# Branch structure of the TensorE tile loop in both aggregation passes

A Trainium2 kernel in raw Bass, reviewed for correctness before it was run.

## The reference

~~~python
import numpy as np
import jax
import jax.numpy as jnp
def _softmax(x, axis=-1):
    return jax.nn.softmax(x, axis=axis)
def _gelu(x):
    return jax.nn.gelu(x, approximate=True)
def _silu(x):
    return jax.nn.silu(x)
def _sigmoid(x):
    return jax.nn.sigmoid(x)
def _layernorm(x, axis=-1, eps=1e-05):
    m = jnp.mean(x, axis=axis, keepdims=True)
    v = jnp.var(x, axis=axis, keepdims=True)
    return (x - m) / jnp.sqrt(v + eps)
def _scatter_add(tgt, idx, src, axis=0):
    return tgt.at[idx].add(src)
def _segment_sum(src, seg, n):
    return jax.ops.segment_sum(src, seg, n)
kernel_name = 'mk_gnn_ffn_d1_gnn_r16_c94e8f'
def setup_inputs(seed: int=0):
    np.random.seed(seed)
    _w = jnp.asarray
    def _rec_inputs():
        import jax
        import jax.numpy as jnp
        _gk = jax.random.key(seed)
        x = -0.000364 + 1 * jax.random.normal(jax.random.fold_in(_gk, 1), (3125, 768), jnp.float32)
        src = jax.random.randint(jax.random.fold_in(_gk, 2), (50000,), 0, 3125, jnp.int32)
        dst = jax.random.randint(jax.random.fold_in(_gk, 3), (50000,), 0, 3125, jnp.int32)
        _o = jnp.argsort(dst, stable=True)
        src = src[_o]
        dst = dst[_o]
        return (x, src, dst)
    x, src, dst = _rec_inputs()
    def _L0_gnn_setup():
        import jax, jax.numpy as jnp
        import numpy as np
        N = 1250
        E_RAND = 20000
        NEG_SLOPE = 0.2
        def gat_layer(x, W, a_src, a_dst, bias, src, dst, heads, out_c, concat):
            n = x.shape[0]
            h = (x @ W).reshape(n, heads, out_c)
            al_s = jnp.einsum('nhc,hc->nh', h, a_src)
            al_d = jnp.einsum('nhc,hc->nh', h, a_dst)
            e = jax.nn.leaky_relu(al_s[src] + al_d[dst], NEG_SLOPE)
            m = jax.ops.segment_max(e, dst, num_segments=n)
            ex = jnp.exp(e - m[dst])
            z = jax.ops.segment_sum(ex, dst, num_segments=n)
            alpha = ex / (z[dst] + 1e-16)
            msg = h[src] * alpha[:, :, None]
            out = jax.ops.segment_sum(msg, dst, num_segments=n)
            out = out.reshape(n, heads * out_c) if concat else out.mean(axis=1)
            return out + bias
        key = jax.random.key(seed)
        ks = jax.random.split(key, 10)
        x = jax.random.normal(ks[0], (N, 768), dtype=jnp.float32)
        src = jax.random.randint(ks[1], (E_RAND,), 0, N)
        dst = jax.random.randint(ks[2], (E_RAND,), 0, N)
        loop = jnp.arange(N)
        edge_index = jnp.stack([jnp.concatenate([src, loop]), jnp.concatenate([dst, loop])])
        s = 1.0 / np.sqrt(768.0)
        W1 = jax.random.normal(ks[3], (768, 768), dtype=jnp.float32) * s
        a_src1 = jax.random.normal(ks[4], (8, 96), dtype=jnp.float32) * 0.1
        a_dst1 = jax.random.normal(ks[5], (8, 96), dtype=jnp.float32) * 0.1
        b1 = jnp.zeros((768,), dtype=jnp.float32)
        W2 = jax.random.normal(ks[6], (768, 768), dtype=jnp.float32) * s
        a_src2 = jax.random.normal(ks[7], (1, 768), dtype=jnp.float32) * 0.1
        a_dst2 = jax.random.normal(ks[8], (1, 768), dtype=jnp.float32) * 0.1
        b2 = jnp.zeros((768,), dtype=jnp.float32)
        return {'x': x, 'edge_index': edge_index, 'W1': W1, 'a_src1': a_src1, 'a_dst1': a_dst1, 'b1': b1, 'W2': W2, 'a_src2': a_src2, 'a_dst2': a_dst2, 'b2': b2}
    _L0_gnn_all = _L0_gnn_setup()
    _L0_gnn_in = {k: v for k, v in _L0_gnn_all.items() if k in ('W1', 'a_src1', 'a_dst1', 'b1', 'W2', 'a_src2', 'a_dst2', 'b2')}
    del _L0_gnn_all
    def _L0_ffn_setup():
        import jax, jax.numpy as jnp
        import numpy as np
        B, T, C, H, E, TOPK, DR = (2, 128, 768, 192, 8, 2, 24)
        def _normalize(v, axis=-1, eps=1e-12):
            return v / jnp.maximum(jnp.linalg.norm(v, axis=axis, keepdims=True), eps)
        key = jax.random.key(seed)
        ks = jax.random.split(key, 16)
        std = 0.02
        n = lambda k, shape, s=std: (s * jax.random.normal(k, shape)).astype(jnp.float32)
        emb = jax.random.normal(ks[3], (E, DR), dtype=jnp.float32)
        emb = emb / (jnp.linalg.norm(emb, axis=-1, keepdims=True) + 1e-08)
        return {'x': jax.random.normal(ks[0], (B, T, C), dtype=jnp.float32), 'router_w': n(ks[1], (E, C)), 'probe_w': n(ks[2], (DR, C)), 'router_emb': emb, 'fatigue': jnp.zeros((E,), jnp.float32), 'energy': jnp.ones((E,), jnp.float32), 'w_fast1': n(ks[4], (E, C, H)), 'w_slow1': n(ks[5], (E, C, H)), 'h_fast1': n(ks[6], (E, C, H), 0.005), 'm_gate1': jax.random.uniform(ks[7], (E,), dtype=jnp.float32), 'b1': jnp.zeros((E, H), jnp.float32), 'w_fast2': n(ks[8], (E, H, C)), 'w_slow2': n(ks[9], (E, H, C)), 'h_fast2': n(ks[10], (E, H, C), 0.005), 'm_gate2': jax.random.uniform(ks[11], (E,), dtype=jnp.float32), 'b2': jnp.zeros((E, C), jnp.float32)}
    _L0_ffn_all = _L0_ffn_setup()
    _L0_ffn_in = {k: v for k, v in _L0_ffn_all.items() if k in ('router_w', 'probe_w', 'router_emb', 'fatigue', 'energy', 'w_fast1', 'w_slow1', 'h_fast1', 'm_gate1', 'b1', 'w_fast2', 'w_slow2', 'h_fast2', 'm_gate2', 'b2')}
    del _L0_ffn_all
    return {'x': x, 'src': src, 'dst': dst, 'L0_gnn_W1': _L0_gnn_in['W1'], 'L0_gnn_a_src1': _L0_gnn_in['a_src1'], 'L0_gnn_a_dst1': _L0_gnn_in['a_dst1'], 'L0_gnn_b1': _L0_gnn_in['b1'], 'L0_gnn_W2': _L0_gnn_in['W2'], 'L0_gnn_a_src2': _L0_gnn_in['a_src2'], 'L0_gnn_a_dst2': _L0_gnn_in['a_dst2'], 'L0_gnn_b2': _L0_gnn_in['b2'], 'L0_ffn_router_w': _L0_ffn_in['router_w'], 'L0_ffn_probe_w': _L0_ffn_in['probe_w'], 'L0_ffn_router_emb': _L0_ffn_in['router_emb'], 'L0_ffn_fatigue': _L0_ffn_in['fatigue'], 'L0_ffn_energy': _L0_ffn_in['energy'], 'L0_ffn_w_fast1': _L0_ffn_in['w_fast1'], 'L0_ffn_w_slow1': _L0_ffn_in['w_slow1'], 'L0_ffn_h_fast1': _L0_ffn_in['h_fast1'], 'L0_ffn_m_gate1': _L0_ffn_in['m_gate1'], 'L0_ffn_b1': _L0_ffn_in['b1'], 'L0_ffn_w_fast2': _L0_ffn_in['w_fast2'], 'L0_ffn_w_slow2': _L0_ffn_in['w_slow2'], 'L0_ffn_h_fast2': _L0_ffn_in['h_fast2'], 'L0_ffn_m_gate2': _L0_ffn_in['m_gate2'], 'L0_ffn_b2': _L0_ffn_in['b2']}
def reference(x, src, dst, L0_gnn_W1, L0_gnn_a_src1, L0_gnn_a_dst1, L0_gnn_b1, L0_gnn_W2, L0_gnn_a_src2, L0_gnn_a_dst2, L0_gnn_b2, L0_ffn_router_w, L0_ffn_probe_w, L0_ffn_router_emb, L0_ffn_fatigue, L0_ffn_energy, L0_ffn_w_fast1, L0_ffn_w_slow1, L0_ffn_h_fast1, L0_ffn_m_gate1, L0_ffn_b1, L0_ffn_w_fast2, L0_ffn_w_slow2, L0_ffn_h_fast2, L0_ffn_m_gate2, L0_ffn_b2):
    import jax
    import jax.numpy as jnp
    def _L0_gnn_ref(x, edge_index, W1, a_src1, a_dst1, b1, W2, a_src2, a_dst2, b2):
        import jax, jax.numpy as jnp
        import numpy as np
        N = 1250
        E_RAND = 20000
        NEG_SLOPE = 0.2
        def gat_layer(x, W, a_src, a_dst, bias, src, dst, heads, out_c, concat):
            n = x.shape[0]
            h = (x @ W).reshape(n, heads, out_c)
            al_s = jnp.einsum('nhc,hc->nh', h, a_src)
            al_d = jnp.einsum('nhc,hc->nh', h, a_dst)
            e = jax.nn.leaky_relu(al_s[src] + al_d[dst], NEG_SLOPE)
            m = jax.ops.segment_max(e, dst, num_segments=n)
            ex = jnp.exp(e - m[dst])
            z = jax.ops.segment_sum(ex, dst, num_segments=n)
            alpha = ex / (z[dst] + 1e-16)
            msg = h[src] * alpha[:, :, None]
            out = jax.ops.segment_sum(msg, dst, num_segments=n)
            out = out.reshape(n, heads * out_c) if concat else out.mean(axis=1)
            return out + bias
        src, dst = (edge_index[0], edge_index[1])
        h = gat_layer(x, W1, a_src1, a_dst1, b1, src, dst, heads=8, out_c=96, concat=True)
        h = jax.nn.elu(h)
        out = gat_layer(h, W2, a_src2, a_dst2, b2, src, dst, heads=1, out_c=768, concat=False)
        return out
    def _L0_ffn_ref(x, router_w, probe_w, router_emb, fatigue, energy, w_fast1, w_slow1, h_fast1, m_gate1, b1, w_fast2, w_slow2, h_fast2, m_gate2, b2):
        import jax, jax.numpy as jnp
        import numpy as np
        B, T, C, H, E, TOPK, DR = (2, 128, 768, 192, 8, 2, 24)
        def _normalize(v, axis=-1, eps=1e-12):
            return v / jnp.maximum(jnp.linalg.norm(v, axis=axis, keepdims=True), eps)
        Bd, Td, Cd = x.shape
        logits = jnp.einsum('btc,ec->bte', x, router_w)
        tok_proxy = x.mean(axis=-1, keepdims=True)
        router_gain = jnp.linalg.norm(router_emb, axis=-1)
        base_bias = 0.02 * tok_proxy
        gain_bias = 0.02 * tok_proxy * router_gain
        tok_unit = _normalize(jnp.einsum('btc,dc->btd', x, probe_w))
        align_bias = 0.02 * jnp.einsum('btd,ed->bte', tok_unit, _normalize(router_emb))
        logits = logits + base_bias + gain_bias + align_bias + 0.1 * energy - 0.1 * fatigue
        g, idx = jax.lax.top_k(logits, TOPK)
        gates = jax.nn.softmax(g, axis=-1)
        N = Bd * Td
        gates_full = jnp.zeros((N, E), x.dtype).at[jnp.arange(N)[:, None], idx.reshape(N, TOPK)].set(gates.reshape(N, TOPK))
        flat_x = x.reshape(N, Cd)
        def body(acc, p):
            wf1, ws1, hf1, mg1, bb1, wf2, ws2, hf2, mg2, bb2, ge = p
            W1 = wf1 + mg1 * ws1 + hf1
            h = jnp.square(jnp.maximum(flat_x @ W1 + bb1, 0.0))
            W2 = wf2 + mg2 * ws2 + hf2
            y = h @ W2 + bb2
            return (acc + ge[:, None] * y, None)
        out, _ = jax.lax.scan(body, jnp.zeros((N, Cd), x.dtype), (w_fast1, w_slow1, h_fast1, m_gate1, b1, w_fast2, w_slow2, h_fast2, m_gate2, b2, gates_full.T))
        return out.reshape(Bd, Td, Cd)
    edge_index = jnp.stack([src, dst])
    x = x + _L0_gnn_ref(_layernorm(x, axis=-1), edge_index, L0_gnn_W1, L0_gnn_a_src1, L0_gnn_a_dst1, L0_gnn_b1, L0_gnn_W2, L0_gnn_a_src2, L0_gnn_a_dst2, L0_gnn_b2)
    x = x + _L0_ffn_ref(_layernorm(x, axis=-1)[None], L0_ffn_router_w, L0_ffn_probe_w, L0_ffn_router_emb, L0_ffn_fatigue, L0_ffn_energy, L0_ffn_w_fast1, L0_ffn_w_slow1, L0_ffn_h_fast1, L0_ffn_m_gate1, L0_ffn_b1, L0_ffn_w_fast2, L0_ffn_w_slow2, L0_ffn_h_fast2, L0_ffn_m_gate2, L0_ffn_b2)[0]
    return x
_drawn_inputs = setup_inputs
def setup_inputs(seed=0):
    import zlib
    import numpy as np
    out = dict(_drawn_inputs(seed))
    spreads = {'L0_gnn_b1': (0.0, 0.1),
     'L0_gnn_b2': (0.0, 0.1),
     'L0_ffn_fatigue': (0.0, 0.49),
     'L0_ffn_energy': (1.0, 0.555),
     'L0_ffn_b1': (0.0, 0.382),
     'L0_ffn_b2': (0.0, 0.1)}
    factors = {'L0_gnn_a_dst2': 2.677, 'L0_ffn_probe_w': 6.951, 'L0_ffn_router_emb': 7.343}
    for name, (base, spread) in spreads.items():
        noise = np.random.default_rng([zlib.crc32(name.encode()), seed]).standard_normal(out[name].shape)
        drawn = base * np.exp(spread * noise) if base else spread * noise
        out[name] = jnp.asarray(drawn.astype(out[name].dtype))
    for name, factor in factors.items():
        out[name] = (out[name] * factor).astype(out[name].dtype)
    return out
~~~

## The kernel before

This version passed the check below.

Parts that the change does not touch are left out, as marked.

~~~python
import concourse.bass as bass
from concourse import mybir
from contextlib import ExitStack
P = 128
N, C, E = 3125, 768, 50000
NB = -(-N // P)
NP = NB * P
KC = C // P
NT = 392
EP = NT * P
RING = 14
UN = 14
BATCH = 7
AHEAD = 4
WIN = 64
WIN_BITS = 6
GUESS = 0x5f3759df
NW = NP // WIN
WPB = P // WIN
TURNS = NT // UN
PICKS = 6
LOOKS = 3
PER = PICKS // LOOKS
GATHERS = UN - PICKS
GT = 8
GROUPS = NT // GT
GPB = 4
LOOK_BLOCKS = GROUPS // GPB
FB = LOOK_BLOCKS + 5
GF = 4
FIRST_GROUPS = (LOOK_BLOCKS + 3) * GPB
LOOKED = FIRST_GROUPS * GF
PACE = 8
SCORES_FROM = 5
QUOTA = 3
ROW_GROUPS = ((0, 4), (4, 4), (8, 4), (12, 4), (16, 4), (20, 2), (22, 2), (24, 1))
LO = 2 * GPB
# ... lines 38 to 40 left out
US = 7
SCAN_AT = 8
STORES_BEFORE1 = 10
EARLY = 8
OPEN_AT1 = 15
HEADS = (8, 1)
ROW = 776
HALF = ROW // 2
HC = ROW // 8
CHUNK = C // 2
ZC = 8
NE, HID, DR = 8, 192, 24
EH = NE * HID
W1_UNITS = EH * KC // C
UNITS = W1_UNITS + 2 * NE
LATE = UNITS - EARLY
SB = 5
XB = 4
RB = 7
PLACES = 4
TOP = 2
HB = HID - P
TILES = (TOP * NP + NE * (P - 1)) // P
TU = 3
RW = NE + DR + NE + 1
NEG = -1e30
SLOPE = 0.2
LN_EPS = 1e-5
f32, i32, u32, u16, bf16 = mybir.dt.float32, mybir.dt.int32, mybir.dt.uint32, mybir.dt.uint16, mybir.dt.bfloat16
ALU = mybir.AluOpType
ACT = mybir.ActivationFunctionType
AX = mybir.AxisListType.X
# ... lines 73 to 88 left out
def gnn_ffn(nc, io, out):
    with ExitStack() as ctx:
        def sb(name, shape, dt=f32):
            return ctx.enter_context(nc.sbuf_tensor(name, shape, dt))
        part_sems, parts_run = [], [0]
        ids = sorted(nc.free_semaphores)
        def sem(name):
            half = len(ids) // 2
            assert len(part_sems) < half
            part_sems.append(nc.alloc_semaphore(name=name, num=ids[parts_run[0] % 2 * half + len(part_sems)]))
# ... lines 99 to 104 left out
        def dram(name, shape):
            return nc.dram_tensor(name, shape, f32).ap()
        score_tab = dram("score_tab", (NP, HEADS[0]))
        lo_rows = nc.dram_tensor("lo_rows", (EP,), bf16).ap()
# ... lines 109 to 133 left out
        def agg_part(n):
            agg_at[0] += n
            assert agg_at[0] <= 2 * ROW + 6 * C
            return work[:, agg_at[0] - n:agg_at[0]]
        onehot = agg_part(UN * WIN).rearrange("p (a n) -> p a n", a=UN)
        next_x = [agg_part(WIN) for _ in range(2)]
        zeros = agg_part(CHUNK + ZC)
# ... lines 141 to 146 left out
        ident = sb("ident", [P, P])
        bit_value = sb("bit_value", [1, UN])
        src_p = sb("src_p", [P, NT], i32)
        src_t = sb("src_t", [P, NT], i32)
# ... lines 151 to 173 left out
        acc = ctx.enter_context(nc.psum_tensor("acc", [P, 4, 512], f32))
        tps = ctx.enter_context(nc.psum_tensor("tps", [P, 2, 512], f32))
        mps = ctx.enter_context(nc.psum_tensor("mps", [P, 2, 512], f32))
# ... lines 177 to 216 left out
        def attention_weights(st, l, k, j, w, vec, prod):
            H = HEADS[l]
# ... lines 219 to 225 left out
        KEPT = at[0]
        assert KEPT + 2 * C <= spare.shape[1]
        def setup():
            misc, made = sem("setup_in"), sem("setup_pool")
            with nc.Block() as block:
# ... lines 231 to 236 left out
                def _(pool):
                    st = Steps(pool, made)
                    nc.gpsimd.iota(iota_f[:, :], pattern=[[1, P]], base=0, channel_multiplier=0,
                                   allow_small_or_imprecise_dtypes=True)
                    for k in range(UN):
                        nc.gpsimd.memset(bit_value[:, k:k + 1], float(1 << k))
                    st.step(nc.gpsimd.memset(ident[:, :], 0.0))
                    nc.gpsimd.affine_select(out=ident[:, :], in_=ident[:, :], compare_op=ALU.not_equal, fill=1.0,
                                            base=0, pattern=[[-1, P]], channel_multiplier=1)
        def features():
            H = HEADS[0]
            L = "_f0"
# ... lines 249 to 265 left out
            LP = NT // 4
# ... lines 267 to 292 left out
            with nc.Block() as block:
# ... lines 294 to 348 left out
                def _(dve):
                    st = Steps(dve, chain_v)
                    V = nc.vector
# ... lines 352 to 372 left out
                    def openings():
# ... lines 374 to 383 left out
                        V.tensor_scalar(below, below, pcol, None, ALU.is_lt)
                        st.step(V.tensor_tensor(more.rearrange("a (t k) -> a t k", k=UN), more.rearrange("a (t k) -> a t k", k=UN),
                                                bit_value[:, :].unsqueeze(1).to_broadcast([1, TURNS, UN]), ALU.mult))
                        V.tensor_reduce(before, below, AX, ALU.add)
                        st.step(V.tensor_reduce(row_scan[0:1, 0, 0:TURNS], more.rearrange("a (t k) -> a t k", k=UN), AX, ALU.add))
                        V.tensor_scalar(win_dst, pcol, float(WIN), None, ALU.mult)
                        V.tensor_copy(open_bits[:, :], row_scan[0:1, 0, 0:TURNS])
# ... lines 391 to 561 left out
        def features_next():
            H = HEADS[0]
            L = "_f1"
# ... lines 565 to 582 left out
            with nc.Block() as block:
# ... lines 584 to 614 left out
                def _(dve):
                    st = Steps(dve, chain_v)
                    V = nc.vector
# ... lines 618 to 706 left out
        def products_scores_first():
            H = HEADS[0]
            L = "_p"
# ... lines 710 to 722 left out
            EW = NT * 8
# ... lines 724 to 728 left out
            W = H * NB
# ... lines 730 to 736 left out
            R = NT // 4
# ... lines 738 to 740 left out
            with nc.Block() as block:
# ... lines 742 to 851 left out
                def _(act):
# ... lines 853 to 873 left out
                    def picks(first):
                        for half in range(0, GPB, 2):
                            for turn in range(half, half + 2):
                                G = first + turn
# ... lines 878 to 881 left out
                            for turn in range(half, half + 2):
                                G = first + turn
# ... lines 884 to 909 left out
                def _(dve):
                    st = Steps(dve, chain_v)
                    V = nc.vector
# ... lines 913 to 982 left out
        def products_scores():
            L = "_q"
# ... lines 985 to 1016 left out
            R = NT // 4
            rows = spot_r(4 * P).rearrange("p (c n) -> p c n", c=4)
            look = (tps, mps)
            with nc.Block() as block:
# ... lines 1021 to 1196 left out
                def _(dve):
                    st = Steps(dve, chain_v)
                    V = nc.vector
# ... lines 1200 to 1261 left out
        def aggregate():
            H = HEADS[0]
            L = "_a0"
# ... lines 1265 to 1269 left out
            ex = values(1, H)
            ex_ps = [mps[:, h, 0:UN * H].rearrange("p (t h) -> p t h", h=H) for h in range(2)]
            iota_ps = tps[:, 1, 0:WIN]
            rows = msg_rows + [edges[:, j * ROW:(j + 1) * ROW] for j in range(RING - len(msg_rows))]
            hot_x = hot_open.rearrange("p (b n) -> p b n", b=NW)
            with nc.Block() as block:
                @block.gpsimd
                def _(pool):
                    nc.gpsimd.memset(zeros, 0.0).then_inc(zero_set, 1)
                    for t in range(NT):
                        k = t % UN
                        if t >= UN:
                            pool.wait_ge(tile_mm, t - UN + 2)
                        pool.indirect_dma_start(rows[k], None, feat_tab[0],
                                                bass.IndirectOffsetOnAxis(ap=src_t[:, t:t + 1], axis=0)).then_inc(row_in[k], 16)
                @block.vector
                def _(dve):
                    V = nc.vector
                    near = iota_ps.unsqueeze(1)
                    def hots(i, j):
                        first = i * UN + j * BATCH
                        if i > 0:
                            dve.wait_ge(batch_mm, i * 2 + j)
                        V.tensor_tensor(onehot[:, j * BATCH:(j + 1) * BATCH, :], near.to_broadcast([P, BATCH, WIN]),
                                        dst_rel[:, first:first + BATCH].unsqueeze(2).to_broadcast([P, BATCH, WIN]),
                                        ALU.is_equal).then_inc(hot_ready, 1)
                    def weights(i):
                        if i >= 2:
                            dve.wait_ge(msg_ready, (i - 1) * UN)
                        V.tensor_copy(ex_ps[i % 2], ex[:, i * UN:(i + 1) * UN, :]).then_inc(ex_set, 1)
                    def messages(i, j):
                        if j == 0:
                            dve.wait_ge(ex_set, i + 2)
                        for k in range(j * BATCH, (j + 1) * BATCH):
                            dve.wait_ge(row_in[k], i * 16 + 16)
                            r3 = rows[k].rearrange("p (h c) -> p h c", h=H)
                            V.tensor_tensor(r3, r3, ex_ps[i % 2][:, k, :].unsqueeze(2).to_broadcast([P, H, HC]),
                                            ALU.mult).then_inc(msg_ready, 1)
                    V.tensor_copy(iota_ps, iota_f[:, 0:WIN]).then_inc(ex_set, 1)
                    dve.wait_ge(ex_set, 1)
                    hots(0, 0)
                    hots(0, 1)
                    weights(0)
                    V.tensor_tensor(hot_x, near.to_broadcast([P, NW, WIN]),
                                    dst_open[:, :].unsqueeze(2).to_broadcast([P, NW, WIN]), ALU.is_equal).then_inc(table_ready, 1)
                    for i in range(TURNS):
                        for j in range(2):
                            if i > 0:
                                hots(i, j)
                            if j == 1 and i < TURNS - 1:
                                weights(i + 1)
                            messages(i, j)
                @block.tensor
                def _(pe):
                    def sums(hot, k, bank, start):
                        row = rows[k]
                        for c in range(WPB):
                            m = nc.tensor.matmul(acc[c * WIN:(c + 1) * WIN, bank, 0:HALF], hot, row[:, c * HALF:(c + 1) * HALF],
                                                 start=start, stop=True, skip_group_check=True)
                            if c == 0 and not start and k % BATCH == 0:
                                m.then_inc(batch_mm, 1)
                        return m
                    def added(i, k, bank):
                        if k % BATCH == 0:
                            pe.wait_ge(hot_ready, i * 2 + (k // BATCH + 1))
                        pe.wait_ge(msg_ready, i * UN + (k + 1))
                        sums(onehot[:, k, :], k, bank, False).then_inc(tile_mm, 1)
                    def opened(b, k, bank):
                        pe.wait_ge(open_ready, b)
                        pe.wait_ge(flushed, b)
                        sums(next_x[bank], k, bank, True).then_inc(open_mm, 1)
                    pe.wait_ge(zero_set, 1)
                    for c in range(WPB):
                        m = nc.tensor.matmul(acc[c * WIN:(c + 1) * WIN, 0, 0:HALF], zeros[:, 0:WIN], zeros[:, 0:HALF], start=True, stop=True,
                                             skip_group_check=True)
                    m.then_inc(open_mm, 1)
                    bits_reg = [pe.alloc_register("bits0")]
                    regs = [pe.alloc_register(f"open0_{j}") for j in range(3)]
                    bank_reg = pe.alloc_register("bank0")
                    pe.reg_mov(bank_reg, 0)
                    def single(i, k, b0, b1):
                        bank = pe.snap(bank_reg, min_val=0, max_val=1)
                        with pe.If(bank > 0):
                            added(i, k, 1)
                        with pe.Else():
                            added(i, k, 0)
                        with pe.If(b1 > b0):
                            with pe.Fori(b0 + 1, b1 + 1) as b:
                                pe.reg_mov(bank_reg, b & 1)
                                bank = pe.snap(bank_reg, min_val=0, max_val=1)
                                with pe.If(bank > 0):
                                    opened(b, k, 1)
                                with pe.Else():
                                    opened(b, k, 0)
                    with pe.Fori(0, TURNS) as i:
                        pe.load(bits_reg, open_bits[0:1, ds(i, 1)])
                        bits = pe.snap(bits_reg[0], min_val=0, max_val=(1 << UN) - 1)
                        for k in range(0, UN, 2):
                            with pe.If((bits & (3 << k)) > 0):
                                pe.load(regs, pair_ends[0:1, ds(i * (UN * 4) + k * 4, 3)])
                                b0, b1, b2 = [pe.snap(r, min_val=0, max_val=NW - 1) for r in regs]
                                single(i, k, b0, b1)
                                single(i, k + 1, b1, b2)
                            with pe.Else():
                                bank = pe.snap(bank_reg, min_val=0, max_val=1)
                                with pe.If(bank > 0):
                                    added(i, k, 1)
                                    added(i, k + 1, 1)
                                with pe.Else():
                                    added(i, k, 0)
                                    added(i, k + 1, 0)
                    nc.tensor.matmul(tps[0:32, 0, 0:1], iota_f[:, 0:32], iota_f[:, 0:1], start=True, stop=True,
                                     skip_group_check=True).then_inc(open_mm, 1)
                @block.scalar
                def _(act):
                    def next_hot(q):
                        if q < NW:
                            if q >= 3:
                                act.wait_ge(open_mm, q - 1)
                            nc.scalar.activation(next_x[q % 2], hot_open[:, q * WIN:(q + 1) * WIN], ACT.Copy).then_inc(open_ready, 1)
                    act.sem_inc(flushed, 1)
                    act.wait_ge(table_ready, 1)
                    next_hot(1)
                    next_hot(2)
                    for b in range(NB):
                        if b >= 2:
                            act.wait_ge(st_out[b % 2], b // 2 * 16)
                        for w in range(WPB):
                            q = b * WPB + w
                            act.wait_ge(open_mm, q + 2)
                            for c in range(WPB):
                                ins = nc.scalar.activation(raw[b % 2][w * WIN:(w + 1) * WIN, c * HALF:(c + 1) * HALF],
                                                           acc[c * WIN:(c + 1) * WIN, q % 2, 0:HALF], ACT.Copy)
                            ins.then_inc(flushed, 1)
                            next_hot(q + 3)
                        act.wait_ge(flushed, (b + 1) * WPB + 1)
                        act.dma_start(agg_raw[b * P:(b + 1) * P, :], raw[b % 2]).then_inc(st_out[b % 2], 16)
                    for j in range(2):
                        act.wait_ge(st_out[j], 16 * ((NB + 1 - j) // 2))
        def aggregate_rows():
            L = "_a1"
            row_in = [sem(f"row_in{k}" + L) for k in range(RING)]
            hot_ready, open_ready, tile_mm, open_mm, ones_set, table_ready = (
                sem(n + L) for n in ("hot_ready", "open_hot", "tile_mm", "open_mm", "ones", "tile_table"))
            flushed, zero_set, batch_mm, apart = (sem(n + L) for n in ("flushed", "zero_set", "batch_mm", "apart"))
            chain_v, bias_in, norm_ready = (sem(n + L) for n in ("dve", "bias_in", "norm_ready"))
            x_in = [sem(f"x_in{j}" + L) for j in range(XB)]
            norm_st, out_st = sem("norm_st" + L), [sem(f"out_st{j}" + L) for j in range(2)]
            x_used, row_ready, xT_ps, xT_ready, lg_ps, lg_ready = (
                sem(n + L) for n in ("x_used", "row", "xT_ps", "xT_ready", "lg_ps", "lg_ready"))
            const_in, emb_ready, k_ps, k_ready = (sem(n + L) for n in ("const_in", "emb_ready", "k_ps", "k_ready"))
            guess = open_tile[:, :]
            neg_dst, neg_ex = big[:, 0:NT], big[:, NT:2 * NT]
            gaps = [big[:, 2 * NT + j * BATCH * WIN:2 * NT + (j + 1) * BATCH * WIN].rearrange("p (t n) -> p t n", t=BATCH)
                    for j in range(2)]
            bias_ps, row_ps = acc[:, 2:4, 0:C // 2], mps[:, :, 0:C // 2]
            at = [0]
            def spot(n):
                at[0] += n
                assert at[0] <= edges.shape[1]
                return edges[:, at[0] - n:at[0]]
            ex, bias = spot(NT), spot(C)
            xs = [spot(C) for _ in range(XB)]
            part = spot(1)
            rows = msg_rows + [spot(ROW) for _ in range(RING - len(msg_rows))]
            assert at[0] <= 2 * NT * 8
            at[0] = 2 * NT * 8
            emb_all, emb_tmp, emb8, probe, embT, fat, sq8 = (spot(n) for n in (NE * DR, NE * DR, DR, C, NE, NE, DR))
            v9, half9 = spot(NE + 1), spot(NE + 1)
            guess9 = spot(NE + 1).bitcast(i32)
            emb_ps, probe_ps = mps[:, 0, 3 * P:3 * P + NE], mps[:, 1, 3 * P:3 * P + KC * NE]
            nr, xT_flat = spare[:, KEPT:KEPT + C], spare[:, KEPT + C:KEPT + 2 * C]
            xTs = xT_flat.rearrange("p (k n) -> p k n", k=KC)
            lg_place = tps[:, 0, 3 * P:3 * P + RW]
            with nc.Block() as block:
                @block.gpsimd
                def _(pool):
                    nc.gpsimd.memset(zeros, 0.0).then_inc(zero_set, 1)
                    pool.wait_ge(ones_set, 1)
                    for t in range(NT):
                        k = t % UN
                        if t >= UN:
                            pool.wait_ge(tile_mm, t - UN + 2)
                        pool.indirect_dma_start(rows[k][:, 0:C], None, feat_tab[1],
                                                bass.IndirectOffsetOnAxis(ap=src_t[:, t:t + 1], axis=0)).then_inc(row_in[k], 16)
                @block.sync
                def _(sp):
                    sp.dma_start(bias, io["b2g"].partition_broadcast(P)).then_inc(bias_in, 16)
                    def load(b):
                        if b >= XB:
                            sp.wait_ge(x_used, b - XB + 1)
                        sp.dma_start(xs[b % XB], io["x"][b * P:(b + 1) * P, :]).then_inc(x_in[b % XB], 16)
                    for dst, src in ((emb_all, io["emb"].rearrange("a b -> (a b)").partition_broadcast(P)),
                                     (emb8[0:NE, :], io["emb"]), (probe[0:DR, :], io["probe_w"]),
                                     (fat, io["fatigue"].partition_broadcast(P)), (const8, io["energy"].partition_broadcast(P)),
                                     (rw[:, :, 0:NE + DR], io["route_wT"].rearrange("(k p) n -> p k n", p=P))):
# ... lines 1466 to 1483 left out
                def _(dve):
                    V = nc.vector
# ... lines 1486 to 1569 left out
                        y = guess.bitcast(f32)
                        for _ in range(3):
                            st.step(V.scalar_tensor_tensor(part, y, v, y, ALU.mult, ALU.mult))
                            st.step(V.tensor_scalar(part, part, -0.5, 1.5, ALU.mult, ALU.add))
                            st.step(V.tensor_tensor(y, y, part, ALU.mult))
                        dve.wait_ge(xT_ps, b + 1)
                        if b > 0:
                            dve.wait_ge(norm_st, 16 * b)
                        V.tensor_scalar(nr, r[:, 0:C], s[:, 0:1], y, ALU.subtract, ALU.mult).then_inc(norm_ready, 2)
                        if b > 1:
                            logits_out(b - 2)
                    constants()
                    for b in range(NB):
                        summed(b)
                    turned(NB - 1)
                    logits_out(NB - 2)
                    logits_out(NB - 1)
                @block.tensor
                def _(pe):
                    def sums(hot, k, bank, start):
                        row = rows[k]
                        for c in range(WPB):
                            n = CHUNK + ZC if c == WPB - 1 else CHUNK
                            m = nc.tensor.matmul(acc[c * WIN:(c + 1) * WIN, bank, 0:n], hot, row[:, c * CHUNK:c * CHUNK + n],
                                                 start=start, stop=True, skip_group_check=True)
                            if c == 0 and not start and k % BATCH == 0:
                                m.then_inc(batch_mm, 1)
                        return m
                    pe.wait_ge(zero_set, 1)
                    for c in range(WPB):
                        m = nc.tensor.matmul(acc[c * WIN:(c + 1) * WIN, 0, 0:CHUNK + ZC], zeros[:, 0:WIN], zeros, start=True, stop=True,
                                             skip_group_check=True)
                    m.then_inc(open_mm, 1)
                    pe.wait_ge(emb_ready, 1)
                    nc.tensor.transpose(emb_ps[0:DR, :], emb8[0:NE, :], ident[0:NE, 0:NE]).then_inc(k_ps, 1)
                    pe.wait_ge(emb_ready, 2)
                    for k in range(KC):
                        m = nc.tensor.matmul(probe_ps[:, k * NE:(k + 1) * NE], probe[0:DR, k * P:(k + 1) * P], embT[0:DR, :],
                                             start=True, stop=True)
                    m.then_inc(k_ps, 1)
                    pe.wait_ge(k_ready, 1)
                    def router(q):
                        pe.wait_ge(xT_ready, q)
                        pe.wait_ge(lg_ready, q)
                        for k in range(KC):
                            m = nc.tensor.matmul(lg_place, xTs[:, k, :], rw[:, k, :], start=(k == 0), stop=(k == KC - 1))
                        m.then_inc(lg_ps, 1)
                    def transposes(q):
                        pe.wait_ge(norm_ready, q)
                        for k in range(KC):
                            m = nc.tensor.transpose(tps[:, k // 3, (k % 3) * P:(k % 3 + 1) * P], nr[:, k * P:(k + 1) * P], ident[:, :])
                        m.then_inc(xT_ps, 1)
                    bits_reg = [pe.alloc_register("bits1")]
                    regs = [pe.alloc_register(f"open1_{j}") for j in range(3)]
                    bank_reg = pe.alloc_register("bank1")
                    pe.reg_mov(bank_reg, 0)
                    def added(i, k, bank):
                        if k % BATCH == 0:
                            pe.wait_ge(hot_ready, i * 2 + (k // BATCH + 1))
                        pe.wait_ge(row_in[k], i * 16 + 16)
                        sums(onehot[:, k, :], k, bank, False).then_inc(tile_mm, 1)
                    def opened(b, k, bank):
                        pe.wait_ge(open_ready, b)
                        pe.wait_ge(flushed, b)
                        sums(next_x[bank], k, bank, True).then_inc(open_mm, 1)
                        if bank == 0:
                            router(b)
                            transposes(b)
                    def single(i, k, b0, b1):
                        bank = pe.snap(bank_reg, min_val=0, max_val=1)
                        with pe.If(bank > 0):
                            added(i, k, 1)
                        with pe.Else():
                            added(i, k, 0)
                        with pe.If(b1 > b0):
                            with pe.Fori(b0 + 1, b1 + 1) as b:
                                pe.reg_mov(bank_reg, b & 1)
                                bank = pe.snap(bank_reg, min_val=0, max_val=1)
                                with pe.If(bank > 0):
                                    opened(b, k, 1)
                                with pe.Else():
                                    opened(b, k, 0)
                    with pe.Fori(0, TURNS) as i:
                        pe.load(bits_reg, open_bits[0:1, ds(i, 1)])
                        bits = pe.snap(bits_reg[0], min_val=0, max_val=(1 << UN) - 1)
                        for k in range(0, UN, 2):
                            with pe.If((bits & (3 << k)) > 0):
                                pe.load(regs, pair_ends[0:1, ds(i * (UN * 4) + k * 4, 3)])
                                b0, b1, b2 = [pe.snap(r, min_val=0, max_val=NW - 1) for r in regs]
                                single(i, k, b0, b1)
                                single(i, k + 1, b1, b2)
                            with pe.Else():
                                bank = pe.snap(bank_reg, min_val=0, max_val=1)
                                with pe.If(bank > 0):
                                    added(i, k, 1)
                                    added(i, k + 1, 1)
                                with pe.Else():
                                    added(i, k, 0)
                                    added(i, k + 1, 0)
                    pe.wait_ge(xT_ready, NW)
                    pe.wait_ge(lg_ready, NW)
                    nc.tensor.matmul(tps[0:32, 1, 400:401], iota_f[:, 0:32], iota_f[:, 0:1], start=True, stop=True,
                                     skip_group_check=True).then_inc(open_mm, 1)
                    router(NW)
                    transposes(NW)
                    router(NW + 2)
                    transposes(NW + 2)
                    router(NW + 4)
                @block.scalar
                def _(act):
                    act.wait_ge(table_ready, 1)
                    for i in range(TURNS):
                        for j in range(2):
                            n, first = i * 2 + j, i * UN + j * BATCH
                            if n > 0:
                                act.wait_ge(hot_ready, n)
                            for k in range(BATCH):
                                ins = nc.scalar.activation(gaps[j][:, k, :], iota_f[:, 0:WIN], ACT.Abs,
                                                           bias=neg_dst[:, first + k:first + k + 1])
                            ins.then_inc(apart, 1)
                            act.wait_ge(apart, n + 1)
                            if i > 0:
                                act.wait_ge(batch_mm, n)
                            for k in range(BATCH):
                                ins = nc.scalar.activation(onehot[:, j * BATCH + k, :], gaps[j][:, k, :], ACT.Relu,
                                                           bias=ex[:, first + k:first + k + 1],
                                                           scale=neg_ex[:, first + k:first + k + 1])
                            ins.then_inc(hot_ready, 1)
        slots = wgf[:, 0:3 * TILES].rearrange("p (c t) -> p c t", c=3)
        b1_all = wgf[:, 200:200 + EH]
        def route():
            L = "_r"
            unit_in, chain_v = sem("unit_in" + L), sem("dve" + L)
            g_sq, g_rt, g_d, g_e, sel_ready, rank_ps = (sem(n + L) for n in ("g_sq", "g_rt", "g_d", "g_e", "sel", "rank_ps"))
            tri_set, tick_p, b1_in, place_ready, place_used = (sem(n + L) for n in ("tri_set", "tick_p", "b1_in", "place", "place_used"))
            def cutter(of):
                at = [0]
                def spot(n):
                    at[0] += n
                    assert at[0] <= of.shape[1], (at[0], of.shape)
                    return of[:, at[0] - n:at[0]]
                return spot
            spot = cutter(edges[:, 0:4 * NT * 8 - NE * C])
            v3 = [spot(NB * NE).rearrange("p (b n) -> p b n", b=NB) for _ in range(5)]
            v1 = [spot(NB) for _ in range(5)]
            idx = spot(NB * NE).bitcast(u32).rearrange("p (b n) -> p b n", b=NB)
            nine = spot(4 * NE)
            token, gate = spot(NB), [spot(NB) for _ in range(TOP)]
            slot_lo, slot_hi = ([spot(NB) for _ in range(TOP)] for _ in range(2))
            sqp = spot(NB * DR).rearrange("p (b n) -> p b n", b=NB)
            xs = cutter(work)
            tri, ones = xs(P), xs(P)
            hot_lo, hot_hi = [xs(P) for _ in range(PLACES)], [xs(2 * TILES) for _ in range(PLACES)]
            texp, tcmp = xs(TILES + 1), xs(TILES * NE)
            slots_ps = tps[:, 0, 0:2 * TILES]
            with nc.Block() as block:
                @block.sync
                def _(sp):
                    def unit(j):
                        place, at = (big, j) if j < W1_UNITS + NE else (w2b, j - W1_UNITS - NE)
                        sp.dma_start(place[:, at * C:(at + 1) * C],
                                     unit_sum[j:j + 1, :, :].rearrange("a p n -> (a p) n")).then_inc(unit_in, 16)
                    sp.dma_start(b1_all, io["b1"].partition_broadcast(P)).then_inc(b1_in, 16)
                    for j in range(UNITS):
                        unit(j)
                    sp.wait_ge(unit_in, 16 * UNITS)
                    sp.wait_ge(b1_in, 16)
                @block.gpsimd
                def _(pool):
                    st = Steps(pool, tick_p)
                    nc.gpsimd.iota(token, pattern=[[P, NB]], base=1, channel_multiplier=1, allow_small_or_imprecise_dtypes=True)
                    st.step(nc.gpsimd.memset(tri, 1.0))
                    nc.gpsimd.affine_select(out=tri, in_=tri, compare_op=ALU.is_gt, fill=0.0, base=0,
                                            pattern=[[1, P]], channel_multiplier=-1)
                    nc.gpsimd.memset(ones, 1.0).then_inc(tri_set, 1)
                @block.tensor
                def _(pe):
                    pe.wait_ge(tri_set, 1)
                    pe.wait_ge(sel_ready, 1)
                    nc.tensor.matmul(mps[:, 0, 0:NB * NE], tri, v3[4].rearrange("p b n -> p (b n)"), start=True, stop=True)
                    nc.tensor.matmul(mps[:, 1, 0:NB * NE], ones, v3[4].rearrange("p b n -> p (b n)"), start=True,
                                     stop=True).then_inc(rank_ps, 1)
                    for n in range(TOP * NB):
                        pe.wait_ge(place_ready, n + 1)
# ... lines 1754 to 1762 left out
                def _(dve):
                    st = Steps(dve, chain_v)
                    V = nc.vector
# ... lines 1766 to 1842 left out
        def experts():
            L = "_e"
# ... lines 1845 to 1849 left out
            W = HID + 1
# ... lines 1851 to 1861 left out
            with nc.Block() as block:
                @block.gpsimd
                def _(pool):
                    pool.sem_inc(xT_ps, TU)
                    pool.sem_inc(y_free, TU)
                    def gather(t):
                        pool.indirect_dma_start(x_rows[t % TU], None, mid_norm,
                                                bass.IndirectOffsetOnAxis(ap=slots[:, 0, t:t + 1].bitcast(i32), axis=0)
                                                ).then_inc(x_in[t % TU], 16)
                    def added(t):
                        pool.wait_ge(y_ready, t + TU + 1)
                        for c in range(2):
# ... lines 1874 to 1882 left out
                    for t in range(TILES):
# ... lines 1884 to 1886 left out
                        if t > 0:
                            added(t - 1)
                    added(TILES - 1)
                    for c in range(2):
                        for k in range(TU):
                            pool.wait_ge(y_st[c][k], n_turns * 16)
                @block.tensor
                def _(pe):
# ... lines 1895 to 1923 left out
                    def exps(i):
                        pe.load(regs, tile_exp[0:1, ds(i * TU, TU + 1)])
                        return [pe.snap(r, min_val=0, max_val=NE - 1) for r in regs]
                    def turn(i, first=False, last=False):
                        before, *e = exps(i)
# ... lines 1929 to 1981 left out
                def _(dve):
                    V = nc.vector
# ... lines 1984 to 1986 left out
                    with dve.Fori(0, n_turns) as i:
                        st.loop(i, 2 * TU)
                        dve.load(regs, tile_exp[0:1, ds(i * TU + 1, TU)])
                        e = [dve.snap(r, min_val=0, max_val=NE - 1) for r in regs]
                        for k in range(TU):
                            t = i * TU + k
# ... lines 1993 to 2010 left out
INPUTS = dict(x="x", W0="L0_gnn_W1", a_src0="L0_gnn_a_src1", a_dst0="L0_gnn_a_dst1", b1g="L0_gnn_b1",
              W1="L0_gnn_W2", a_src1="L0_gnn_a_src2", a_dst1="L0_gnn_a_dst2", b2g="L0_gnn_b2",
              emb="L0_ffn_router_emb", probe_w="L0_ffn_probe_w", fatigue="L0_ffn_fatigue", energy="L0_ffn_energy")
def kernel(**inputs):
# ... lines 2015 to 2026 left out
    arrays["src_rows"] = np.ascontiguousarray(
        src.reshape(P, TURNS, UN)[:, :, 0:PICKS].transpose(2, 1, 0)).reshape(PICKS, TURNS * P)
    arrays["src_low"] = np.ascontiguousarray(src.reshape(P, NT).T).reshape(NT // 4, 4 * P)
    arrays["src_t"] = np.ascontiguousarray(src.reshape(NT, P).T)
# ... lines 2031 to 2050 left out
    io = {k: nc.dram_tensor("in_" + k, a.shape, mybir.dt.from_np(a.dtype), kind="ExternalInput").ap()
          for k, a in arrays.items()}
    out = [nc.dram_tensor(f"out_rows{c}", (NP + P, C // 2), f32, kind="ExternalOutput").ap() for c in range(2)]
# ... lines 2054 to 2057 left out
~~~

## The change

Both edge aggregation loops run 14 tiles per turn on TensorE and test `open_bits` once per pair of tiles to see whether a destination window opens there. A window spans about eight tiles, so most pairs open nothing. The change tests four tiles at once and, when none of their bits is set, issues the four accumulations straight through with one bank test. Otherwise it falls back to the existing pair code, and the last two tiles of a turn stay a pair.

~~~diff
--- before.py
+++ after.py
@@ -1363,22 +1363,31 @@
                                     opened(b, k, 0)
                     with pe.Fori(0, TURNS) as i:
                         pe.load(bits_reg, open_bits[0:1, ds(i, 1)])
                         bits = pe.snap(bits_reg[0], min_val=0, max_val=(1 << UN) - 1)
-                        for k in range(0, UN, 2):
+                        def pair(k):
                             with pe.If((bits & (3 << k)) > 0):
                                 pe.load(regs, pair_ends[0:1, ds(i * (UN * 4) + k * 4, 3)])
                                 b0, b1, b2 = [pe.snap(r, min_val=0, max_val=NW - 1) for r in regs]
                                 single(i, k, b0, b1)
                                 single(i, k + 1, b1, b2)
                             with pe.Else():
-                                bank = pe.snap(bank_reg, min_val=0, max_val=1)
-                                with pe.If(bank > 0):
-                                    added(i, k, 1)
-                                    added(i, k + 1, 1)
-                                with pe.Else():
-                                    added(i, k, 0)
-                                    added(i, k + 1, 0)
+                                inside(k, 2)
+                        def inside(k, n):
+                            bank = pe.snap(bank_reg, min_val=0, max_val=1)
+                            with pe.If(bank > 0):
+                                for t in range(k, k + n):
+                                    added(i, t, 1)
+                            with pe.Else():
+                                for t in range(k, k + n):
+                                    added(i, t, 0)
+                        for k in range(0, UN - 2, 4):
+                            with pe.If((bits & (15 << k)) > 0):
+                                pair(k)
+                                pair(k + 2)
+                            with pe.Else():
+                                inside(k, 4)
+                        pair(UN - 2)
                     nc.tensor.matmul(tps[0:32, 0, 0:1], iota_f[:, 0:32], iota_f[:, 0:1], start=True, stop=True,
                                      skip_group_check=True).then_inc(open_mm, 1)
                 @block.scalar
                 def _(act):
@@ -1651,22 +1660,31 @@
                                     opened(b, k, 0)
                     with pe.Fori(0, TURNS) as i:
                         pe.load(bits_reg, open_bits[0:1, ds(i, 1)])
                         bits = pe.snap(bits_reg[0], min_val=0, max_val=(1 << UN) - 1)
-                        for k in range(0, UN, 2):
+                        def pair(k):
                             with pe.If((bits & (3 << k)) > 0):
                                 pe.load(regs, pair_ends[0:1, ds(i * (UN * 4) + k * 4, 3)])
                                 b0, b1, b2 = [pe.snap(r, min_val=0, max_val=NW - 1) for r in regs]
                                 single(i, k, b0, b1)
                                 single(i, k + 1, b1, b2)
                             with pe.Else():
-                                bank = pe.snap(bank_reg, min_val=0, max_val=1)
-                                with pe.If(bank > 0):
-                                    added(i, k, 1)
-                                    added(i, k + 1, 1)
-                                with pe.Else():
-                                    added(i, k, 0)
-                                    added(i, k + 1, 0)
+                                inside(k, 2)
+                        def inside(k, n):
+                            bank = pe.snap(bank_reg, min_val=0, max_val=1)
+                            with pe.If(bank > 0):
+                                for t in range(k, k + n):
+                                    added(i, t, 1)
+                            with pe.Else():
+                                for t in range(k, k + n):
+                                    added(i, t, 0)
+                        for k in range(0, UN - 2, 4):
+                            with pe.If((bits & (15 << k)) > 0):
+                                pair(k)
+                                pair(k + 2)
+                            with pe.Else():
+                                inside(k, 4)
+                        pair(UN - 2)
                     pe.wait_ge(xT_ready, NW)
                     pe.wait_ge(lg_ready, NW)
                     nc.tensor.matmul(tps[0:32, 1, 400:401], iota_f[:, 0:32], iota_f[:, 0:1], start=True, stop=True,
                                      skip_group_check=True).then_inc(open_mm, 1)
~~~

## The check

The check is the build for the chip, then a run in the instruction-level simulator with its race detector on. The run must end, and the outputs must be finite and agree with the reference within bounds. The ways it can end:

A. it passes
B. a data race: two accesses to the same memory (SBUF, PSUM or DRAM) that nothing orders, a PSUM bank conflict among them
C. a semaphore race: a wait that different increments can meet, or an increment or clear that is not ordered with a wait and can change what the wait sees
D. deadlock or hang: instructions wait on each other for ever, whether the build finds the cycle, the simulator stops, or the run times out
E. NaN or inf turns up in an output or on the way
F. wrong values: finite, but they differ from the reference by more than the check allows
G. a read of memory that was never written or still holds another tile's data, or an access out of bounds
H. the build refuses the kernel: no space, an operand or instruction that the hardware rules do not allow, or a check of the builder such as low-precision accumulation
I. the chip stops the program with an error

## The review, before the run

The change touches only TensorE control flow in `aggregate` and `aggregate_rows`. The question is whether every tile still gets the same waits, matmuls and increments in the same order, and whether the longer body still builds.

**Coverage of tiles.** `range(0, UN - 2, 4)` with `UN = 14` gives 0, 4, 8, which covers tiles 0 to 11. `pair(UN - 2)` covers 12 and 13. Each tile is added once per turn, so `tile_mm` still rises by 14 per turn and by 392 in all. The gathers' wait `tile_mm, t - UN + 2` keeps its meaning.

**Mask.** `15 << k` is at most 3840 and lies inside `(1 << UN) - 1`. The four bits are the union of `3 << k` and `3 << (k + 2)`, which are the masks the two pairs test. If the union is zero, the old code would have taken both `Else` arms. No window opens there, so `bank_reg` cannot change between the four tiles and one snapshot in `inside(k, 4)` is enough. If the union is nonzero, `pair(k)` and `pair(k + 2)` are the old code. `inside` takes a fresh snapshot on each call, so a bank switch in the first pair is seen by the second.

**Batch boundary.** `BATCH = 7`, so tile 7 falls inside group 4..7. The wait `hot_ready, i * 2 + (k // BATCH + 1)` lives in `added`, which is called per tile, and is not hoisted. Tile 7 therefore still waits for count 2i + 2.

VectorE or ScalarE produces that count after `batch_mm` reaches 2i + 1, which tile 0's first matmul raises in an earlier group. No cycle appears. `sums` still raises `batch_mm` at tiles 0 and 7, two per turn.

**Messages and rows.** `msg_ready, i * UN + (k + 1)` and `row_in[k], i * 16 + 16` remain per tile. VectorE finishes the messages of batch 0 before it needs `batch_mm` to build the next one-hots, so tiles 4, 5 and 6 can run before tile 7's data exist. A row is reused only after the next tile's `tile_mm`, which follows any `opened` on that row in program order. The Trainium skill's tensor engine page states that matmuls complete in program order.

**PSUM.** `added` writes the current bank, while ScalarE or VectorE flushes the other one after `open_mm`. In `aggregate`, ScalarE waits for `open_mm` at q + 2 before it reads window q. Reopening that bank as window q + 2 waits for `flushed` at q + 2, which is the initial 1 plus q + 1 flushes. None of this moved. Accumulation flags are unchanged: in `acc`, `start=True` occurs only in `opened` and in the initial zero matmuls.

**Router work in the second pass.** `router(b)` and `transposes(b)` remain inside `opened` for bank 0. They run once per even window, in the same place relative to the tiles.

**Python scoping.** `pair` names `inside` before it is defined, but the first call comes after both definitions. `k`, `n` and `t` are local, while `i`, `bits` and `regs` come from the enclosing function. Each `pe.Else()` directly follows its own `pe.If` at the same depth. The old code already nested a complete If/Else and a `Fori` inside an If that had an Else.

**Registers and cached values.** This place deserves the least trust. For the pairs inside a group of four, `bits & (3 << k)` is now computed inside an arm, and its value is used only there. Expressions such as `i * UN + 1` were already computed separately in sibling arms, and that version passed.

Three more `bank` snapshots exist per loop body, in arms exclusive with the pair code, so the peak of live registers should not rise. Only an allocator that never frees a snapshot would suffer, going from about 56 to 59 per loop.

**Code size.** Static `added` calls go from 56 to 80 per loop, which is 48 more matmuls. The executed matmul stream is identical and fewer branches run, so a timeout is no nearer.

**Numerics.** The order of accumulation is the same, so the results should match the earlier version.

Chances: A 93%, B 1%, C 1%, D 1%, E 0.5%, F 1%, G 0.5%, H 1.5%, I 0.5%.

Forecast: A.

## The result

The version passed the check.

## An earlier try

An earlier version of this change failed with a data race:

~~~text
PsumBankConflict: PSUM bank conflict (core 0): PE WRITE(tps) and the earlier DVE READ(tps) both use PSUM bank 5, partitions 0-31, and nothing orders them: the earlier instruction is DVE instruction #2341 and engine PE is only synchronized with DVE instructions through #2337. Two engines may not access one 2048-byte PSUM bank within the same 32-partition quadrant at the same time, reads included and whether or not their bytes overlap (here partitions 0-127 on DVE and 0-31 on PE): the bank is one single-ported RAM per partition and the hardware does not arbitrate. On trn2 the NEFF runs to completion and NRT reports TRAINIUM_NC_ERROR_TYPE_PSUM_COLLISION (NRT_EXEC_COMPLETED_WITH_ERR, code 1004), a colliding read can return corrupted data and a colliding Activation or DVE write is mostly dropped; measured for every pairing of a PE write, an Activation read or write and a DVE read or write in one block, clean across quadrants and across banks. Order the two with a semaphore wait, or put them on different banks. (neuron-cc's scheduler fences such pairs, in a pass concourse does not run; Tile serializes the accesses to each PSUM bank.)
[cut]
~~~

From that version to this one:

~~~diff
--- before.py
+++ after.py
@@ -1678,18 +1678,20 @@
                                 for t in range(k, k + n):
                                     added(i, t, 0)
                         for k in range(0, UN - 2, 4):
                             with pe.If((bits & (15 << k)) > 0):
                                 pair(k)
                                 pair(k + 2)
                             with pe.Else():
                                 inside(k, 4)
                         pair(UN - 2)
+                    pe.wait_ge(xT_ready, NW)
+                    pe.wait_ge(lg_ready, NW)
                     nc.tensor.matmul(tps[0:32, 1, 400:401], iota_f[:, 0:32], iota_f[:, 0:1], start=True, stop=True,
                                      skip_group_check=True).then_inc(open_mm, 1)
                     router(NW)
                     transposes(NW)
                     router(NW + 2)
                     transposes(NW + 2)
                     router(NW + 4)
                 @block.scalar
                 def _(act):
~~~

## Which parts matter

Each of these was run through the same check:

- the change without its part at lines 1374 to 1380 (from `bank = pe.snap(bank_reg, min_val=0, max_val=1)`) of the kernel before: failed with a data race ("RaceCondition: Single-core race (core 0) / WRITE(work) without proper synchronization with prior op WRITE(work) which is Activation instruction #314, but this WRITE is only synchronized with Activation instructions through #313. / Prior Instruction I-6470 : ACT Activation wait:S[open_table_a0]>=1 out=[dt.float32@work_set+2512:[[6160, 128], [1, 64]]] in=[dt.float32@wg_set+64:[[4608, 128], [1, 64]], 0, 1, 0] func=ActivationFunctionType.Copy  update:S[open_hot_a0]++1")

## Why

**Same tiles, same order.** With `UN = 14`, `range(0, UN - 2, 4)` gives 0, 4 and 8, and `pair(UN - 2)` takes 12 and 13. Each turn issues fourteen `added` calls, in the old order. `15 << k` is the union of the masks of `pair(k)` and `pair(k + 2)`, so `inside(k, 4)` runs only where both old `Else` arms would have run. A three-bit mask would let an opening at the fourth tile pass unopened (not run).

**The bank.** After it is set to 0 before the loop, `bank_reg` changes only in `single`. No opening lies in a group sent to `inside(k, 4)`, so one `pe.snap(bank_reg, ...)` serves all four tiles. Each `inside` call takes its own snapshot, so a switch in `pair(k)` is seen by `pair(k + 2)`. One snapshot per turn would add tiles to the wrong window (not run).

**The batch boundary.** Tile 7 lies inside group 4..7. Its `hot_ready` wait and its `batch_mm` increment are inside `added` and `sums`, so both remain at tile 7. From turn 1 on, count 2i + 2 needs `batch_mm` at 2i + 1, which tile 0 of the same turn has already raised. Waiting for tile 7's one-hots before tile 0 would make a cycle (not run).

**The run with a part left out.** Old lines 1374 to 1380 are the `Else` body in `aggregate`. Their replacement also holds the group loop and `pair(UN - 2)`. Without it, `pair` is defined there and never called, so the first pass accumulates no tile and opens no window.

`open_mm` then gets only two increments: the zero matmuls and the closing matmul into `tps[0:32, 0, 0:1]`. That satisfies `act.wait_ge(open_mm, q - 1)` at q = 3, and ScalarE writes `next_x[1]` again. The printed prior write, with input `wg_set+64` and the `open_table_a0` wait, fits `next_hot(1)`.

In the full code the count of 2 comes from `opened(1)`, which has waited on `open_ready`. That wait is what orders ScalarE's two writes. The run shows the tile loop carries this order; it does not test the four-tile grouping itself.

**The earlier try.** Its group code was already there; what it lacked were the two waits after the second loop:

`pe.wait_ge(xT_ready, NW)`
`pe.wait_ge(lg_ready, NW)`

`acc` takes four banks, so `tps[:, 1]` is bank 5, as reported. `transposes` writes columns 0 to 383 of it for k = 3..5. The closing matmul writes column 400 of the same bank on partitions 0-31. Disjoint columns do not help.

VectorE read that bank in instruction #2341, and PE was ordered only through #2337. `router(NW)` makes both waits, but it stands after the matmul. Making them first removed the failure. The VectorE read is left out above; taking it as the copy of the transposed rows is an inference.

The first pass needs no such wait for `iota_ps`: that lies in `tps[:, 1, 0:WIN]`, while its closing matmul writes `tps[:, 0]`.

**Not settled.** The kernel before already has the two waits, so no run shows whether the old pair loop would race without them. No run separates the two waits, and none leaves out the second pass's group loop. The gain in speed is not shown.

## On a chip

The PSUM page of the Trainium skill states that hardware does not arbitrate two engines on one bank and quadrant, so the order before the closing matmul into bank 5 rests on the semaphore waits alone. The simulator passed with them, but no chip run is shown, and nothing shown says whether the longer TensorE loop body is faster there.

## The review in hindsight

The forecast was right. The deciding step was that the four bits "are the union of `3 << k` and `3 << (k + 2)`", together with the fresh snapshot in every `inside` call and the per-tile wait at tile 7. That makes the executed matmul stream the same as before.

The PSUM paragraph covers `acc` and rightly says "None of this moved"; it does not examine `tps`, whose order after the loop the change does not touch either. The closing matmul into `tps[0:32, 1, 400:401]` shares a bank with the output of `transposes`, and the two waits just above it are what order it after VectorE. The earlier try failed exactly there. The review gave least trust to registers and cached values, where no run above shows trouble. For `tps` the printed code shows the point: `router` makes both waits but comes after the matmul, so an order has to stand before the matmul, and the two separate waits give it.

## What to carry to other kernels

When a branch over pairs is widened to larger groups, check that the new mask is exactly the union of the old ones, that the leftover items are issued, and that waits at batch boundaries inside a group remain per item. Then read the instructions just after the loop: a small matmul that only raises a semaphore still claims its whole PSUM bank in the quadrants it writes. Its waits must stand before it, since the same waits in the next helper come too late. Where one engine rewrites a buffer after waiting for another engine's increments, find which increment carries the order, because another increment reaching the same count need not carry it.
